# A change to a kernel

A Trainium2 kernel in raw Bass. Each change is traced through the code before it is run; then its result is given, and at the end why.

## The inputs

The reference program's inputs, by name, type and shape:

~~~text
L0_attn_a_x: float32 [16, 512, 256]
L0_attn_a_in_proj_w: float32 [256, 1024]
L0_attn_a_in_proj_b: float32 [1024]
L0_attn_a_conv_w: float32 [512, 1, 4]
L0_attn_a_conv_b: float32 [512]
L0_attn_a_x_proj_w: float32 [512, 544]
L0_attn_a_x_proj_b: float32 [544]
L0_attn_a_dt_proj_w: float32 [16, 512]
L0_attn_a_dt_proj_b: float32 [512]
L0_attn_a_D: float32 [512]
L0_attn_a_out_proj_w: float32 [512, 256]
L0_attn_a_out_proj_b: float32 [256]
L0_attn_b_w_q: float32 [256, 256]
L0_attn_b_w_k: float32 [256, 256]
L0_attn_b_w_v: float32 [256, 256]
L0_ffn_Wr: float32 [256, 8]
L0_ffn_W1: float32 [8, 256, 1024]
L0_ffn_b1: float32 [8, 1024]
L0_ffn_W2: float32 [8, 1024, 256]
L0_ffn_b2: float32 [8, 256]
~~~

## The kernel

This version passes the check below. Parts that the changes do not touch are left out, as marked.

~~~python
from contextlib import ExitStack
import numpy as np
import concourse.bass as bass
from concourse import mybir
ACT = mybir.ActivationFunctionType
ALU = mybir.AluOpType
AX = mybir.AxisListType
F32 = mybir.dt.float32
BF16 = mybir.dt.bfloat16
F32R = mybir.dt.float32r
U32 = mybir.dt.uint32
P = 128
B, T, C = 16, 512, 256
NT, NC = T // P, C // P
DI, NS, DC = 512, 16, 4
ND = DI // P
E, H, K = 8, 1024, 2
NH = H // P
CAP = int(T / E * 1.25)
HALF = B // 2
ROWS = HALF * CAP
NR = ROWS // P
SLOTS = 2 * E * ROWS
EPS = 1e-5
FAR = float(2 * SLOTS)
# ... lines 26 to 30 left out
DEEP = 4
ADDED = (5, 9, 17, 18, 19, 20, 21, 22, 23, 26, 27)
XW = DI + 48
class Count:
    def __init__(self, sem, per, ahead=0):
        self.sem, self.per, self.ahead = sem, per, ahead
    def grant(self, eng):
        eng.sem_inc(self.sem, self.per * self.ahead)
    def at(self, row, n):
        value = (row + self.ahead) * self.per + n
        return max(value, 0) if isinstance(value, int) else value
LOGITS = 1
MASK = LOGITS + 2 * NT + 2
# ... lines 44 to 53 stand in the diff
        self.below, self.e8 = sb("r_below", [P, NT, 8]), sb("r_e8", [P, NT, 8])
        self.esum, self.einv = sb("r_esum", [P, NT]), sb("r_einv", [P, NT])
        self.prob = sb("r_prob", [P, NT, K])
        self.mpos, self.pos = sb("r_mpos", [P, NT, K, E]), sb("r_pos", [P, NT, K])
        self.keep, self.cpos = sb("r_keep", [P, NT, K]), sb("r_cpos", [P, NT, K])
        self.slot, self.dead = sb("r_slot", [P, NT, K]), sb("r_dead", [P, NT, K])
        self.send = sb("r_send", [P, NT * K], U32)
        self.steps = Count(sem("r_steps"), ROUTE_STEPS)
        self.held = Count(sem("r_held"), 1)
        self.x_mm, self.x_ev = Count(sem("r_x_mm"), NC), Count(sem("r_x_ev"), NC)
        self.l_mm, self.p_mm = Count(sem("r_l_mm"), 1), Count(sem("r_p_mm"), 1)
        self.mask_ready = Count(sem("r_mask_ready"), 1)
        self.below_ready, self.e8_ready = Count(sem("r_below_ready"), 1), Count(sem("r_e8_ready"), 1)
        self.done = Count(sem("r_done"), 1)
        self.pool_held = Count(sem("r_pool_held"), 1)
        self.sent = Count(sem("r_sent"), 16 * NT * K)
class Norm:
    def __init__(self, sb, sem, k, name):
        self.k = k
        self.stats, self.ln = sb(name + "_stats", [P, NT, 6]), sb(name + "_ln", [P, 6, NT])
        self.steps = Count(sem(name + "_steps"), NT + 6)
        self.rstd_ready = Count(sem(name + "_rstd_ready"), 1)
        self.ready = Count(sem(name + "_ready"), NT)
def norm_stats(dve, n, x, row):
    done = n.steps
# ... lines 79 to 84 left out
    dve.tensor_tensor(diff, me, mo, ALU.subtract).then_inc(done.sem, 1)
    dve.scalar_tensor_tensor(sq, m2e, C * EPS, m2o, ALU.add, ALU.add).then_inc(done.sem, 1)
# ... lines 87 to 90 left out
    dve.scalar_tensor_tensor(var, sq, 1.0 / C, diff, ALU.mult, ALU.add).then_inc(done.sem, 1)
def norm_rstd(pool, n, row):
    pool.wait_ge(n.steps.sem, n.steps.at(row, NT + 6))
    pool.tensor_tensor(n.ln[:, 5, :], n.ln[:, 4, :], n.k.minus_half[:], ALU.pow).then_inc(n.rstd_ready.sem, 1)
def norm_apply(dve, n, x, xn, row):
    dve.wait_ge(n.rstd_ready.sem, n.rstd_ready.at(row, 1))
# ... lines 97 to 109 stand in the diff
    act.wait_ge(r.l_mm.sem, r.l_mm.at(row - 1, 1))
    act.activation(r.xnT[:, k, :], r.xbanks[k], ACT.Copy).then_inc(r.x_ev.sem, 1)
def route_logits(pe, r, row):
    pe.wait_ge(r.x_ev.sem, r.x_ev.at(row, NC))
    pe.wait_ge(r.done.sem, r.done.at(row - 1, 1))
    for j in range(NT):
        for k in range(NC):
            mm = pe.matmul(r.lbank[:, j * E:(j + 1) * E], r.xnT[:, k, j * P:(j + 1) * P], r.k.w_router[:, k, :],
                           start=(k == 0), stop=(k == NC - 1))
    mm.then_inc(r.l_mm.sem, 1)
def route_best(dve, r, row):
    done = r.steps
    dve.wait_ge(r.l_mm.sem, r.l_mm.at(row, 1))
    dve.tensor_copy(r.logits[:], r.lbank[:, 0:NT * E].rearrange("p (j e) -> p j e", e=E)).then_inc(done.sem, 1)
# ... lines 124 to 132 left out
    dve.tensor_tensor(r.below[:], r.best[:], r.best[:, :, 0:1].to_broadcast([P, NT, 8]),
                      ALU.subtract).then_inc(r.below_ready.sem, 1)
# ... lines 135 to 145 left out
def route_places(pe, r, row):
    pe.wait_ge(r.mask_ready.sem, r.mask_ready.at(row, 1))
    for j in range(NT):
        for i in range(j + 1):
            mm = pe.matmul(r.pbank[:, j * E:(j + 1) * E], r.k.ones[:] if i < j else r.k.earlier[:], r.maskb[:, i, :],
                           start=(i == 0), stop=(i == j))
    mm.then_inc(r.p_mm.sem, 1)
def route_slots(dve, r, row):
    done = r.steps
# ... lines 155 to 159 left out
    places = r.pbank[:, 0:NT * E].rearrange("p (j e) -> p j e", e=E).unsqueeze(2).to_broadcast([P, NT, K, E])
# ... lines 161 to 172 left out
    base = r.k.row_base[:, bass.ds(row, 1)].unsqueeze(2).to_broadcast([P, NT, K])
    dve.wait_ge(done.sem, done.at(row, PLACES + 6))
    dve.tensor_tensor(r.slot[:], r.slot[:], base, ALU.add).then_inc(done.sem, 1)
    share = r.k.share[:, bass.ds(row, 1), :].rearrange("p a (j k) -> p (a j) k", k=K)
    fetch = r.k.fetch[:, bass.ds(row, 1), :].rearrange("p a (j k) -> p (a j) k", k=K)
# ... lines 178 to 191 stand in the diff
def columns(ap):
    return ap.rearrange("(m p) -> p m", p=P)
def build_kit(nc, ctx, w):
    k = Kit()
    def sb(name, shape, dt=F32):
        return ctx.enter_context(nc.sbuf_tensor(name, shape, dt))
    def sem(name):
        return ctx.enter_context(nc.semaphore(name))
    k.ident, k.identb = sb("ident", [P, P]), sb("identb", [P, P], BF16)
    k.earlier, k.ones = sb("earlier", [P, P], BF16), sb("ones", [P, P], BF16)
    k.future = sb("future", [P, T], BF16)
# ... lines 203 to 206 left out
    k.share, k.fetch = sb("share", [P, B, NT * K]), sb("fetch", [P, B, NT * K], U32)
    k.zero = sb("zero", [P, 4 * C])
    def dram(name, shape):
        return nc.dram_tensor(name, shape, F32, kind="Internal").ap()
    k.slots, k.results = dram("slots", (SLOTS, C)), dram("results", (SLOTS, C))
    k.x1, k.x3 = dram("x_after_mamba", (B, T, C)), dram("x_after_attention", (B, T, C))
    k.b_rows = dram("b_rows", (2, NS, T))
    made, shaped, loaded = sem("made"), sem("shaped"), sem("kit_loaded")
    with nc.Block() as block:
        @block.gpsimd
        def _(pool):
            for t, v in ((k.ident, 0.0), (k.identb, 0.0), (k.earlier, 0.0), (k.ones, 1.0), (k.future, 0.0),
# ... lines 219 to 221 left out
            for t in (k.ident, k.identb):
                pool.affine_select(out=t[:], in_=t[:], compare_op=ALU.not_equal, fill=1.0, base=0,
# ... lines 224 to 234 left out
        def _(sp):
            sp.dma_start(k.w_router[:], w["Wr"].rearrange("(k p) e -> p k e", p=P)).then_inc(loaded, 16)
            for turn in range(2 * E):
                sp.dma_start(k.b1[:, turn, :], columns(w["b1"][turn % E])).then_inc(loaded, 16)
            sp.wait_ge(loaded, 16 * (1 + 2 * E))
    return k
def mamba_phase(nc, k, w):
    with ExitStack() as ctx:
        def sb(name, shape, dt=F32):
            return ctx.enter_context(nc.sbuf_tensor(name, shape, dt))
        def sem(name):
            return ctx.enter_context(nc.semaphore(name))
# ... lines 247 to 251 left out
        xt, xnT = sb("xt", [P, NT, C]), sb("xnT", [P, NC, T])
        norm = Norm(sb, sem, k, "norm")
# ... lines 254 to 261 left out
        ys = ctx.enter_context(nc.psum_tensor("ys", [P, ND, T], F32))
        ring = ctx.enter_context(nc.psum_tensor("ring", [P, 2, T], F32))
        ob = ctx.enter_context(nc.psum_tensor("ob", [P, 2, T], F32))
        tail_of_xc = xc[:, :, DC - 1:]
        r = Router(sb, sem, k, [ob[:, 0, :], ob[:, 1, :]], ob[:, 0, :], ob[:, 1, :])
        loaded, cleared, dt_cleared, halved = sem("loaded"), sem("cleared"), sem("dt_cleared"), sem("halved")
        bias_one, zeroed = sem("bias_one"), sem("zeroed")
        x_ld, x1_ld, x1_st = Count(sem("x_ld"), 16), Count(sem("x1_ld"), 16), Count(sem("x1_st"), 16)
# ... lines 270 to 272 left out
        TJ, IJ, SJ = 0, NC, NC + ND
        DJ = SJ + 2
        UJ = [SJ + 1] + [DJ + ND + m for m in range(ND - 1)]
# ... lines 276 to 290 left out
        def load_consts(sp):
            ws = [(w_in[:], w["in_proj_w"].rearrange("(k p) n -> p k n", p=P)),
# ... lines 293 to 300 left out
            for dst, src in ws:
                sp.dma_start(dst, src).then_inc(loaded, 16)
            sp.wait_ge(dt_cleared, 1)
            sp.dma_start(w_dt[0:NS, :], w["dt_proj_w"]).then_inc(loaded, 16)
            sp.dma_start(w_dt[NS:NS + 1, :], w["dt_proj_b"].rearrange("(a n) -> a n", a=1)).then_inc(loaded, 16)
            sp.wait_ge(bias_one, 2)
            sp.dma_start(b_db[0:NS, :], w["x_proj_b"][0:NS].rearrange("(n a) -> n a", a=1)).then_inc(loaded, 16)
            sp.dma_start(b_db[32:48, :], w["x_proj_b"][NS:2 * NS].rearrange("(n a) -> n a", a=1)).then_inc(loaded, 16)
        def load_x(sp, row):
            sp.wait_ge(job_mm.sem, job_mm.at(row - 1, TJ + NC))
            sp.dma_start(xt[:], w["x"][row].rearrange("(j p) c -> p j c", p=P)).then_inc(x_ld.sem, 16)
        def load_x1(sp, row):
            sp.wait_ge(r.norm.ready.sem, r.norm.ready.at(row - 1, NT))
# ... lines 314 to 340 left out
        def input_step(pool, row, par, s):
            g, dt, part = step_of(s)
# ... lines 343 to 349 left out
        def turned(act, row, par, c):
            act.wait_ge(job_mm.sem, job_mm.at(row, TJ + c + 1))
            act.activation(xnT[:, c, :], ring[:, (par + TJ + c) % 2, :], ACT.Copy).then_inc(job_ev.sem, 1)
# ... lines 353 to 400 left out
        def decay_step(act, row, par, s):
            g, dt, part = step_of(s)
# ... lines 403 to 463 left out
        def turn(pe, row, par, c):
            bank = job_bank(pe, row, par, TJ + c)
            pe.wait_ge(norm.ready.sem, norm.ready.at(row, NT))
            for j in range(NT):
                mm = pe.transpose(bank[:, j * P:(j + 1) * P], xt[:, j, c * P:(c + 1) * P], k.ident[:])
            mm.then_inc(job_mm.sem, 1)
        def in_proj(pe, row, par, job, m):
            bank = job_bank(pe, row, par, job)
            pe.wait_ge(job_ev.sem, job_ev.at(row, TJ + NC))
            for c in range(NC):
                mm = pe.matmul(bank, w_in[:, c, m * P:(m + 1) * P], xnT[:, c, :], start=(c == 0), stop=(c == NC - 1))
            mm.then_inc(job_mm.sem, 1)
        def x_proj_small(pe, row, par, half):
            bank = job_bank(pe, row, par, SJ) if half == 0 else ring[:, (par + SJ) % 2, :]
            pe.wait_ge(xc_ready.sem, xc_ready.at(row, (half + 1) * ND // 2))
            for d in range(half * ND // 2, (half + 1) * ND // 2):
                mm = pe.matmul(bank[0:48, :], w_x[:, d, DI:], hx[:, d, :], start=(d == 0), stop=(d == ND - 1))
            if half == 1:
                mm.then_inc(job_mm.sem, 1)
        def x_proj(pe, row, par, m, half):
            bank = job_bank(pe, row, par, UJ[m]) if half == 0 else ring[:, (par + UJ[m]) % 2, :]
            for d in range(half * ND // 2, (half + 1) * ND // 2):
                mm = pe.matmul(bank, w_x[:, d, m * P:(m + 1) * P], hx[:, d, :], start=(d == 0), stop=(d == ND - 1))
            if half == 1:
                mm.then_inc(job_mm.sem, 1)
        def dt_proj(pe, row, par, m):
            bank = job_bank(pe, row, par, DJ + m)
            pe.wait_ge(job_ev.sem, job_ev.at(row, SJ + 1))
            pe.matmul(bank, w_dt[:, m * P:(m + 1) * P], db[0:32, :], start=True, stop=True).then_inc(job_mm.sem, 1)
        def sum_step(pe, row, s):
            g, dt, part = step_of(s)
# ... lines 495 to 501 left out
            for i in range(terms):
                mm = pe.matmul(ys[:, dt, :], k.ident[:], hs[:, s % DEEP, i, :], start=(g == 0 and part == 0 and i == 0),
                               stop=(g == NG - 1 and part == GN // SN - 1 and i == terms - 1))
            mm.then_inc(summed.sem, 1)
        def out_proj(pe, row, par, j):
# ... lines 507 to 510 left out
            for d in range(ND):
                mm = pe.matmul(ob[:, h, q * C:(q + 1) * C], sz[:, par, d, j * P:(j + 1) * P], w_out[:, d, :],
# ... lines 513 to 523 left out
        def is_row(row, n):
            return isinstance(row, int) and row == n
# ... lines 526 to 529 left out
        with nc.Block() as block:
# ... lines 531 to 637 left out
            def _(dve):
                dve.wait_ge(loaded, 16 * CONSTS)
# ... lines 640 to 644 left out
                def first_part(row, par, s):
                    if s == 0:
                        dve.wait_ge(x_ld.sem, x_ld.at(row, 16))
# ... lines 648 to 698 left out
            def _(pe):
                pe.wait_ge(loaded, 16 * CONSTS)
# ... lines 701 to 719 left out
                def one_row(row, par):
                    for s in range(STEPS):
# ... lines 722 to 724 left out
                        if not first(row):
# ... lines 726 to 728 left out
                            if s == 21:
                                for c in range(NC):
                                    route_transpose(pe, r, row - 1, c)
# ... lines 732 to 740 left out
                for c in range(NC):
                    route_transpose(pe, r, B - 1, c)
                route_logits(pe, r, B - 1)
                route_places(pe, r, B - 1)
class Mixer:
    def __init__(self, sb, sem, name, k, copies, ahead, first=0):
        self.k, self.copies, self.first = k, copies, first
        self.index = sb(name + "_index", [P, copies, NT * K], U32)
        self.got, self.share = sb(name + "_got", [P, copies, NT * K, C]), sb(name + "_share", [P, NT * K])
        self.index_ready = Count(sem(name + "_index_ready"), 1)
# ... lines 751 to 778 stand in the diff
            return ctx.enter_context(nc.sbuf_tensor(f"{name}_{n}", shape, dt))
        def sem(n):
            return ctx.enter_context(nc.semaphore(f"{name}_{n}"))
        TURNS = 2 * E
        HN = 2
        HW = ROWS // HN
        TJ = 3
        WP = 4
        HB = 4
        w1, w2 = sb("w1", [P, 2, NC, H]), sb("w2", [P, NH, C])
        w1_hi, w1_lo = (sb(n, [P, 2, NC, H], F32R) for n in ("w1_hi", "w1_lo"))
        w2_hi, w2_lo = (sb(n, [P, 2, NH, C], F32R) for n in ("w2_hi", "w2_lo"))
        b1, b2 = sb("b1", [P, 2, NH]), sb("b2", [P, 2, C])
        rows = sb("rows", [P, 2, NR, C])
# ... lines 793 to 795 left out
        y = sb("y", [P, 2, NR, C])
        tbank = ctx.enter_context(nc.psum_tensor(name + "_tbank", [P, 2, 512], F32))
        hbank = ctx.enter_context(nc.psum_tensor(name + "_hbank", [P, 4, 512], F32))
        ybank = ctx.enter_context(nc.psum_tensor(name + "_ybank", [P, 2, 512], F32))
        if out is not None:
            xa, xo = sb("xa", [P, 2, NT, C]), sb("xo", [P, 2, NT, C])
            mixer = Mixer(sb, sem, "mix", k, 1, 1)
            x_ld = [Count(sem(f"x_ld{i}"), 16) for i in range(2)]
            xo_st = [Count(sem(f"xo_st{i}"), 16, ahead=1) for i in range(2)]
        w1_loaded, w2_loaded = [Count(sem(f"w1_loaded{i}"), 16) for i in range(2)], Count(sem("w2_loaded"), 16)
        loaded = [Count(sem(f"loaded{i}"), 32) for i in range(2)]
        w_hi, w_lo = Count(sem("w_hi"), 2 * WP), Count(sem("w_lo"), 2 * WP, ahead=2)
        stored, y_free = Count(sem("stored"), 16), Count(sem("y_free"), 1)
        b1_ready = Count(sem("b1_ready"), 1)
        t_mm, t_hi, t_lo = Count(sem("t_mm"), TJ), Count(sem("t_hi"), TJ), Count(sem("t_lo"), TJ, ahead=1)
# ... lines 811 to 813 left out
        def load(sp, turn, par, e):
            sp.wait_ge(w_lo.sem, w_lo.at(turn - 2, WP))
            sp.dma_start(w1[:, par], w["W1"][e].rearrange("(k p) h -> p k h", p=P)).then_inc(w1_loaded[par].sem, 16)
            sp.wait_ge(y_ev.sem, y_ev.at(turn - 2, NR))
            for dst, src in ((rows[:, par], k.slots[bass.ds(turn * ROWS, ROWS)].rearrange("(r p) c -> p r c", p=P)),
                             (b2[:, par], w["b2"][e].partition_broadcast(P))):
                sp.dma_start(dst, src).then_inc(loaded[par].sem, 16)
            sp.wait_ge(w_lo.sem, w_lo.at(turn - 1, 2 * WP))
# ... lines 822 to 828 left out
        def weight_high(act, turn, pair, par, piece):
            if piece == 0:
                act.wait_ge(w1_loaded[par].sem, w1_loaded[par].at(pair, 16))
            elif piece == WP:
                act.wait_ge(w2_loaded.sem, w2_loaded.at(turn, 16))
            act.wait_ge(y_mm.sem, y_mm.at(turn - 2, NR))
            full, high, low = weight_piece(piece, par)
            act.activation(high, full, ACT.Copy).then_inc(w_hi.sem, 1)
        def weight_low(pool, turn, par, piece):
            pool.wait_ge(w_hi.sem, w_hi.at(turn, piece + 1))
            full, high, low = weight_piece(piece, par)
            pool.tensor_tensor(low, full, high.bitcast(F32), ALU.subtract).then_inc(w_lo.sem, 1)
        def turn_rows(pe, turn, pair, par, jobs):
            if 0 in jobs:
                pe.wait_ge(loaded[par].sem, loaded[par].at(pair, 32))
            for job in jobs:
                if job < 2:
                    pe.wait_ge(t_lo.sem, t_lo.at(turn - 1, TJ - job))
                    for r in range(4):
                        mm = pe.transpose(tbank[:, job, r * P:(r + 1) * P], rows[:, par, r, job * P:(job + 1) * P],
                                          k.ident[:])
                else:
                    pe.wait_ge(t_lo.sem, t_lo.at(turn, 1))
                    for c in range(NC):
                        mm = pe.transpose(tbank[:, 0, c * P:(c + 1) * P], rows[:, par, 4, c * P:(c + 1) * P], k.ident[:])
                mm.then_inc(t_mm.sem, 1)
# ... lines 855 to 858 left out
        def turned_high(act, turn, jobs=range(TJ)):
            for job in jobs:
                act.wait_ge(t_mm.sem, t_mm.at(turn, job + 1))
                high, bank = turned_part(rowsT_hi, job)
                act.activation(high, bank, ACT.Copy).then_inc(t_hi.sem, 1)
        def turned_low(dve, turn, jobs=range(TJ)):
            for job in jobs:
                dve.wait_ge(t_hi.sem, t_hi.at(turn, job + 1))
                high, bank = turned_part(rowsT_hi, job)
                low, bank = turned_part(rowsT_lo, job)
                dve.tensor_tensor(low, bank, high.bitcast(F32), ALU.subtract).then_inc(t_lo.sem, 1)
        def first_product(pe, turn, par):
            for m in range(NH):
                for n in range(HN):
                    job = m * HN + n
                    if job == 0:
                        pe.wait_ge(t_lo.sem, t_lo.at(turn, TJ))
                        pe.wait_ge(w_lo.sem, w_lo.at(turn, WP))
                    pe.wait_ge(h_ev.sem, h_ev.at(turn, job - 3))
                    for c in range(NC):
                        ws, rs = slice(m * P, (m + 1) * P), slice(n * HW, (n + 1) * HW)
                        pe.matmul(hbank[:, job % 4, 0:HW], w1_hi[:, par, c, ws], rowsT_hi[:, c, rs], start=(c == 0), stop=False)
                        pe.matmul(hbank[:, job % 4, 0:HW], w1_hi[:, par, c, ws], rowsT_lo[:, c, rs], start=False, stop=False)
                        mm = pe.matmul(hbank[:, job % 4, 0:HW], w1_lo[:, par, c, ws], rowsT_hi[:, c, rs], start=False,
                                       stop=(c == NC - 1))
                    mm.then_inc(h_mm.sem, 1)
# ... lines 885 to 891 left out
        def split_hidden(dve, turn, m):
# ... lines 893 to 895 left out
            dve.tensor_tensor(hT_lo[:, m, :], h[:, m % HB, :], hT_hi[:, m, :].bitcast(F32),
                              ALU.subtract).then_inc(h_lo.sem, 1)
        def second_product(pe, turn, par, parts):
            if 0 in parts:
                pe.wait_ge(w_lo.sem, w_lo.at(turn, 2 * WP))
            for r in parts:
                pe.wait_ge(y_ev.sem, y_ev.at(turn, r - 1))
                for m in range(NH):
                    if r == 0:
                        pe.wait_ge(h_lo.sem, h_lo.at(turn, m + 1))
                    bank, rs = ybank[:, (par + r) % 2, 0:C], slice(r * P, (r + 1) * P)
                    pe.matmul(bank, hT_hi[:, m, rs], w2_hi[:, par, m, :], start=(m == 0), stop=False)
                    pe.matmul(bank, hT_hi[:, m, rs], w2_lo[:, par, m, :], start=False, stop=False)
                    mm = pe.matmul(bank, hT_lo[:, m, rs], w2_hi[:, par, m, :], start=False, stop=(m == NH - 1))
# ... lines 910 to 923 left out
        def load_x(sp, row, nth, par):
            sp.wait_ge(mixer.steps.sem, mixer.steps.at(row - 2, 1 + NT * K))
            sp.dma_start(xa[:, par], k.x3[bass.ds(row, 1)].rearrange("a (j p) c -> p (a j) c", p=P)).then_inc(x_ld[par].sem, 16)
        def mix_row(dve, row, nth, par):
            dve.wait_ge(x_ld[par].sem, x_ld[par].at(nth, 16))
            dve.wait_ge(xo_st[par].sem, xo_st[par].at(nth - 1, 16))
            mix(dve, mixer, row, row, 0, xa[:, par], xo[:, par])
        def store_row(sp, row, par):
            sp.wait_ge(mixer.steps.sem, mixer.steps.at(row, 1 + NT * K))
            sp.dma_start(out[bass.ds(row, 1)].rearrange("a (j p) c -> p (a j) c", p=P), xo[:, par]).then_inc(xo_st[par].sem, 16)
# ... lines 934 to 946 left out
        with nc.Block() as block:
# ... lines 948 to 984 left out
            def _(act):
# ... lines 986 to 991 left out
                def one_turn(turn, next_pair, par, row):
                    act.activation(b1[:, par, :], k.b1[:, bass.ds(turn, 1), :].rearrange("p a m -> p (a m)"),
                                   ACT.Copy).then_inc(b1_ready.sem, 1)
# ... lines 995 to 1003 left out
            def _(dve):
# ... lines 1005 to 1010 left out
                def one_turn(turn, next_pair, par, row):
                    for m in range(NH):
                        split_hidden(dve, turn, m)
                    if not last(turn):
                        turned_low(dve, turn + 1, range(TJ - 1))
                    second_bias(dve, turn, par, range(2))
                    if not last(turn):
                        turned_low(dve, turn + 1, range(TJ - 1, TJ))
# ... lines 1019 to 1023 left out
            def _(pool):
                w_lo.grant(pool)
                for piece in range(2 * WP):
                    weight_low(pool, 0, 0, piece)
                def one_turn(turn, next_pair, par, row):
                    if not last(turn):
                        for piece in range(WP):
                            weight_low(pool, turn + 1, 1 - par, piece)
                    if mixes(row):
                        pool.wait_ge(stored.sem, stored.at(turn - 1, 16))
                        mix_fetch(pool, mixer, row, row, 0)
                    if not last(turn):
                        for piece in range(WP, 2 * WP):
                            weight_low(pool, turn + 1, 1 - par, piece)
# ... lines 1038 to 1040 left out
def attention_phase(nc, k, w):
    with ExitStack() as ctx:
        def sb(name, shape, dt=F32):
            return ctx.enter_context(nc.sbuf_tensor("a_" + name, shape, dt))
        def sem(name):
            return ctx.enter_context(nc.semaphore("a_" + name))
# ... lines 1047 to 1053 stand in the diff
        total, inverse = sb("total", [P, NT]), sb("inverse", [P, NT])
        x3 = sb("x3", [P, NT, C])
        ring = ctx.enter_context(nc.psum_tensor("a_ring", [P, 2, T], F32))
# ... lines 1057 to 1082 stand in the diff
            dve.wait_ge(max_ready.sem, max_ready.at(row, 2 * i + 1))
            dve.tensor_scalar(bias[:, i:i + 1], top[:, i:i + 1], -GAMMA, None, ALU.mult).then_inc(max_ready.sem, 1)
        def add_attention(dve, row, par, i):
            dve.wait_ge(exp_ready.sem, exp_ready.at(row, i + 1))
            dve.reciprocal(inverse[:, i:i + 1], total[:, i:i + 1]).then_inc(inv_ready.sem, 1)
            dve.wait_ge(inv_ready.sem, inv_ready.at(row, i + 1))
            dve.wait_ge(x3_st.sem, x3_st.at(row - 1, 16))
            dve.wait_ge(o_mm.sem, o_mm.at(row, i + 1))
            dve.scalar_tensor_tensor(x3[:, i, :], obank[:, i % 2, 0:C], inverse[:, i:i + 1], x2[:, par, i, :],
                                     ALU.mult, ALU.add).then_inc(x3_ready.sem, 1)
        def probs_turned(act, row, i):
# ... lines 1094 to 1097 left out
                act.wait_ge(o_mm.sem, o_mm.at(row, i - 1))
            act.activation(prT[:, i % 2, 0:(i + 1) * P], tbank[:, i % 2, 0:(i + 1) * P], ACT.Copy).then_inc(p_ev.sem, 1)
        def qkv_copy(act, row, job):
            act.wait_ge(qkv_mm.sem, qkv_mm.at(row, job + 1))
# ... lines 1102 to 1110 stand in the diff
                act.wait_ge(p_mm.sem, p_mm.at(row - 1, i + 3))
            else:
                act.wait_ge(p_mm.sem, p_mm.at(row, i - 1))
            act.wait_ge(x3_ready.sem, x3_ready.at(row - 1, NT))
            act.activation(pr[:, i % 2, 0:(i + 1) * P], sbank[:, i % 2, 0:(i + 1) * P], ACT.Exp, bias=bias[:, i:i + 1],
                           scale=GAMMA, accum_out=total[:, i:i + 1]).then_inc(exp_ready.sem, 1)
        def bank_of(job):
            return job % 2 if job < 2 * NC else 1
        def qkv(pe, row, job):
            if job < 2:
                pe.wait_ge(t_ev.sem, t_ev.at(row, NC))
            else:
                pe.wait_ge(qkv_ev.sem, qkv_ev.at(row, job if job > 2 * NC else job - 1))
# ... lines 1124 to 1140 stand in the diff
                pe.wait_ge(qkv_ev.sem, qkv_ev.at(row, 2 * NC))
            if i < 2:
                pe.wait_ge(exp_ready.sem, exp_ready.at(row - 1, i + 3))
            else:
                pe.wait_ge(exp_ready.sem, exp_ready.at(row, i - 1))
            bank = sbank[:, i % 2, :]
            pe.matmul(bank[:, 0:(i + 1) * P], k.identb[:], k.future[:, T - (i + 1) * P:], start=True, stop=False)
            for c in range(NC):
                mm = pe.matmul(bank[:, 0:(i + 1) * P], qT[:, c, i * P:(i + 1) * P], kT[:, c, 0:(i + 1) * P], start=False,
                               stop=(c == NC - 1))
            mm.then_inc(s_mm.sem, 1)
        def turn(pe, row, c):
            pe.wait_ge(norm.ready.sem, norm.ready.at(row, NT))
            pe.wait_ge(qkv_ev.sem, qkv_ev.at(row - 1, QKV))
            if c == 0:
                pe.wait_ge(r.steps.sem, r.steps.at(row - 2, PLACES))
            for j in range(NT):
                mm = pe.transpose(ring[:, c, j * P:(j + 1) * P], xn[:, j, c * P:(c + 1) * P], k.ident[:])
            mm.then_inc(t_mm.sem, 1)
        def turn_probs(pe, row, i):
# ... lines 1161 to 1165 left out
            for j in range(i + 1):
                mm = pe.transpose(tbank[:, i % 2, j * P:(j + 1) * P], pr[:, i % 2, j * P:(j + 1) * P], k.ident[:])
            mm.then_inc(p_mm.sem, 1)
        def values(pe, row, i):
# ... lines 1170 to 1176 left out
            for j in range(i + 1):
                mm = pe.matmul(obank[:, i % 2, 0:C], prT[:, i % 2, j * P:(j + 1) * P], v[:, j, :], start=(j == 0),
                               stop=(j == i))
            mm.then_inc(o_mm.sem, 1)
# ... lines 1181 to 1188 left out
        def is_row(row, n):
            return isinstance(row, int) and row == n
        with nc.Block() as block:
            @block.sync
            def _(sp):
                load_x(sp, 0)
                for t, n in ((wq, "w_q"), (wk, "w_k"), (wv, "w_v")):
                    sp.dma_start(t[:], w[n].rearrange("(k p) n -> p k n", p=P)).then_inc(loaded, 16)
                load_x(sp, 1)
                def one_row(row, par):
                    if not (is_row(row, B - 2) or is_row(row, B - 1)):
# ... lines 1200 to 1202 left out
                sp.wait_ge(x3_st.sem, x3_st.at(B - 1, 16))
            @block.gpsimd
            def _(pool):
                mix_fetch(pool, mixer, 0, 0, 0)
                norm_rstd(pool, norm, 0)
                mix_fetch(pool, mixer, 1, 1, 0)
# ... lines 1209 to 1228 stand in the diff
                    probs(act, row, 0)
                    probs(act, row, 1)
                    qkv_copy(act, row, 2 * NC)
                    if not is_row(row, 0):
# ... lines 1233 to 1235 left out
                    qkv_copy(act, row, 2 * NC + 1)
                    probs_turned(act, row, 1)
                    probs_turned(act, row, 2)
                    probs(act, row, 3)
# ... lines 1240 to 1246 stand in the diff
                        route_turned(act, r, row, c)
                rows(act, one_row)
                route_exp(act, r, B - 1)
            @block.vector
# ... lines 1251 to 1264 stand in the diff
                    if not is_row(row, B - 1):
                        norm_stats(dve, norm, x2[:, 1 - par], row + 1)
                    row_max(dve, row, 3)
# ... lines 1268 to 1280 stand in the diff
            @block.tensor
# ... lines 1282 to 1288 stand in the diff
                    scores(pe, row, 0)
                    scores(pe, row, 1)
                    if not is_row(row, 0):
                        route_logits(pe, r, row - 1)
                    qkv(pe, row, 2 * NC)
                    if not is_row(row, 0):
# ... lines 1295 to 1305 left out
                    if not is_row(row, B - 1):
# ... lines 1307 to 1309 left out
                    if not is_row(row, B - 1):
                        for job in range(2 * NC):
                            qkv(pe, row + 1, job)
                    for c in range(NC):
                        if is_row(row, B - 1):
# ... lines 1315 to 1321 stand in the diff
def combine_phase(nc, k, out):
    with ExitStack() as ctx:
        def sb(name, shape, dt=F32):
            return ctx.enter_context(nc.sbuf_tensor("c_" + name, shape, dt))
        def sem(name):
            return ctx.enter_context(nc.semaphore("c_" + name))
        xa, xo = sb("xa", [P, 2, NT, C]), sb("xo", [P, 2, NT, C])
        mixer = Mixer(sb, sem, "mix", k, 2, 2, first=HALF)
        x_ld = [Count(sem(f"x_ld{i}"), 16) for i in range(2)]
        stored = [Count(sem(f"stored{i}"), 16, ahead=1) for i in range(2)]
        with nc.Block() as block:
            @block.sync
            def _(sp):
                with sp.Fori(0, HALF // 2) as pair:
                    for par in range(2):
                        turn = 2 * pair + par
                        sp.wait_ge(mixer.steps.sem, mixer.steps.at(turn - 2, 1 + NT * K))
                        sp.dma_start(xa[:, par], k.x3[bass.ds(turn + HALF, 1)].rearrange("a (j p) c -> p (a j) c", p=P)) \
                            .then_inc(x_ld[par].sem, 16)
            @block.gpsimd
            def _(pool):
                with pool.Fori(0, HALF // 2) as pair:
                    for par in range(2):
                        mix_fetch(pool, mixer, 2 * pair + par + HALF, pair, par)
            @block.vector
            def _(dve):
                mixer.steps.grant(dve)
                with dve.Fori(0, HALF // 2) as pair:
                    for par in range(2):
                        dve.wait_ge(x_ld[par].sem, x_ld[par].at(pair, 16))
# ... lines 1352 to 1354 left out
            def _(act):
                for par in range(2):
                    stored[par].grant(act)
                with act.Fori(0, HALF // 2) as pair:
                    for par in range(2):
                        turn = 2 * pair + par
                        act.wait_ge(mixer.steps.sem, mixer.steps.at(turn, 1 + NT * K))
# ... lines 1362 to 1392 left out
~~~

## The check

Each version is built for the chip and then run in the instruction-level simulator with its race detector on. The run must end, and the outputs must be finite and agree with the reference within bounds. A version can fail by a data race, a semaphore race, a deadlock, NaN or inf, wrong values, a read of memory that it has not written, or a refusal by the build. The simulator fills memory that was never written with NaN and refuses most reads of bytes that still belong to an earlier tile. The race detector takes semaphore waits and drains, with what follows from them, as order. Queue order serves between TensorE's matmuls and transposes, except in the row-tile case below; on another engine it does not order a compute instruction's write after an earlier compute instruction's read, whatever the distance. It also counts as data races, when nothing orders them, two engines on one PSUM bank and 32-partition quadrant, reads included; two matmuls from different row tiles of one tiling mode into one bank and quadrant; and two Pool instructions in which different Q7 cores both read or both write the same 16 partitions, the cores being counted from each operand's start partition. A wait on an engine's compute instruction covers its earlier compute instructions. Most reads of SBUF or PSUM bytes last written under another tensor's name are refused, padding included.

## Change 1, to the kernel above

~~~diff
--- before.py
+++ after.py
@@ -44,10 +44,11 @@
 PLACES = MASK + 3
 ROUTE_STEPS = PLACES + 9
 class Router:
-    def __init__(self, sb, sem, k, xbanks, lbank, pbank):
+    def __init__(self, sb, sem, k, xbanks, lbank, pbank, copies=1):
+        self.copies = copies
         self.k, self.xbanks, self.lbank, self.pbank = k, xbanks, lbank, pbank
         self.norm = Norm(sb, sem, k, "r_norm")
-        self.xn, self.xnT = sb("r_xn", [P, NT, C]), sb("r_xnT", [P, NC, T])
+        self.xn, self.xnT = sb("r_xn", [P, copies, NT, C]), sb("r_xnT", [P, NC, T])
         self.logits, self.best = sb("r_logits", [P, NT, E]), sb("r_best", [P, NT, 8])
         self.which, self.whichf = sb("r_which", [P, NT, 8], U32), sb("r_whichf", [P, NT, K])
         self.mask, self.maskb = sb("r_mask", [P, NT, K, E]), sb("r_maskb", [P, NT, E], BF16)
@@ -97,13 +98,13 @@
     for j in range(NT):
         dve.tensor_scalar(xn[:, j, :], x[:, j, :], n.ln[:, 3, j:j + 1], n.ln[:, 5, j:j + 1],
                           ALU.subtract, ALU.mult).then_inc(n.ready.sem, 1)
-def route_norm(dve, r, x, row):
-    dve.wait_ge(r.sent.sem, r.sent.at(row - 1, 16 * NT * K))
-    norm_apply(dve, r.norm, x, r.xn, row)
-def route_transpose(pe, r, row, k):
+def route_norm(dve, r, x, row, copy=0):
+    dve.wait_ge(r.sent.sem, r.sent.at(row - r.copies, 16 * NT * K))
+    norm_apply(dve, r.norm, x, r.xn[:, copy], row)
+def route_transpose(pe, r, row, k, copy=0):
     pe.wait_ge(r.norm.ready.sem, r.norm.ready.at(row, NT))
     for j in range(NT):
-        mm = pe.transpose(r.xbanks[k][:, j * P:(j + 1) * P], r.xn[:, j, k * P:(k + 1) * P], r.k.ident[:])
+        mm = pe.transpose(r.xbanks[k][:, j * P:(j + 1) * P], r.xn[:, copy, j, k * P:(k + 1) * P], r.k.ident[:])
     mm.then_inc(r.x_mm.sem, 1)
 def route_turned(act, r, row, k):
     act.wait_ge(r.x_mm.sem, r.x_mm.at(row, k + 1))
@@ -178,14 +179,15 @@
     dve.tensor_tensor(share, r.prob[:], r.keep[:], ALU.mult).then_inc(done.sem, 1)
     dve.wait_ge(done.sem, done.at(row, PLACES + 7))
     dve.tensor_copy(fetch, r.slot[:]).then_inc(done.sem, 1)
+    dve.wait_ge(r.sent.sem, r.sent.at(row - 1, 16 * NT * K))
     dve.tensor_tensor(r.send[:].rearrange("p (j k) -> p j k", k=K), r.slot[:], r.dead[:],
                       ALU.add).then_inc(r.done.sem, 1)
-def route_send(pool, r, row, n):
+def route_send(pool, r, row, n, copy=0):
     if n == 0:
         pool.wait_ge(r.done.sem, r.done.at(row, 1))
         pool.sem_inc(r.pool_held.sem, 1)
     pool.indirect_dma_start(
-        r.k.slots, bass.IndirectOffsetOnAxis(ap=r.send[:, n:n + 1], axis=0), r.xn[:, n // K, :], None,
+        r.k.slots, bass.IndirectOffsetOnAxis(ap=r.send[:, n:n + 1], axis=0), r.xn[:, copy, n // K, :], None,
         bounds_check=SLOTS - 1, oob_is_err=False).then_inc(r.sent.sem, 16)
 class Kit:
     pass
@@ -751,28 +753,36 @@
         self.pool_held = sem(name + "_pool_held")
         self.fetched = [Count(sem(f"{name}_fetched{i}"), 16 * NT * K) for i in range(copies)]
         self.steps = Count(sem(name + "_steps"), 1 + NT * K, ahead)
-def mix_fetch(pool, x, row, nth, copy):
+def mix_fetch(pool, x, row, nth, copy, parts=range(NT * K)):
     turn = row - x.first
+    if 0 in parts:
+        mix_index(pool, x, row, turn, copy)
+    for s in parts:
+        pool.indirect_dma_start(x.got[:, copy, s, :], None, x.k.results,
+                                bass.IndirectOffsetOnAxis(ap=x.index[:, copy, s:s + 1], axis=0),
+                                bounds_check=SLOTS - 1, oob_is_err=False).then_inc(x.fetched[copy].sem, 16)
+def mix_index(pool, x, row, turn, copy):
     pool.wait_ge(x.steps.sem, x.steps.at(turn - x.copies, 1 + NT * K))
     pool.tensor_copy(x.index[:, copy, :], x.k.fetch[:, bass.ds(row, 1), :].rearrange("p a s -> p (a s)")) \
         .then_inc(x.index_ready.sem, 1)
     pool.wait_ge(x.index_ready.sem, x.index_ready.at(turn, 1))
     pool.sem_inc(x.pool_held, 1)
-    for s in range(NT * K):
-        pool.indirect_dma_start(x.got[:, copy, s, :], None, x.k.results,
-                                bass.IndirectOffsetOnAxis(ap=x.index[:, copy, s:s + 1], axis=0),
-                                bounds_check=SLOTS - 1, oob_is_err=False).then_inc(x.fetched[copy].sem, 16)
-def mix(dve, x, row, nth, copy, base, out):
+def mix(dve, x, row, nth, copy, base, out, choices=range(K)):
     done, turn = x.steps, row - x.first
-    dve.tensor_copy(x.share[:], x.k.share[:, bass.ds(row, 1), :].rearrange("p a s -> p (a s)")).then_inc(done.sem, 1)
-    dve.wait_ge(x.fetched[copy].sem, x.fetched[copy].at(nth, 16 * NT * K))
-    for kk in range(K):
+    if 0 in choices:
+        mix_shares(dve, x, row, nth, copy)
+    for kk in choices:
         dve.wait_ge(done.sem, done.at(turn, 1 + kk * NT))
         for j in range(NT):
             at = j * K + kk
             dve.scalar_tensor_tensor(out[:, j, :], x.got[:, copy, at, :], x.share[:, at:at + 1],
                                      (base if kk == 0 else out)[:, j, :], ALU.mult, ALU.add).then_inc(done.sem, 1)
-    dve.wait_ge(done.sem, done.at(turn, 1 + NT * K))
+    if K - 1 in choices:
+        dve.wait_ge(done.sem, done.at(turn, 1 + NT * K))
+def mix_shares(dve, x, row, nth, copy):
+    done = x.steps
+    dve.tensor_copy(x.share[:], x.k.share[:, bass.ds(row, 1), :].rearrange("p a s -> p (a s)")).then_inc(done.sem, 1)
+    dve.wait_ge(x.fetched[copy].sem, x.fetched[copy].at(nth, 16 * NT * K))
 def experts_phase(nc, k, w, name, out=None):
     with ExitStack() as ctx:
         def sb(n, shape, dt=F32):
@@ -1047,7 +1057,9 @@
         GAMMA = 1.0 / float(np.sqrt(np.float32(C)))
         wq, wk, wv = (sb(n, [P, NC, C]) for n in ("wq", "wk", "wv"))
         xa, x2 = sb("xa", [P, NT, C]), sb("x2", [P, 2, NT, C])
-        xn, xnT = sb("xn", [P, NT, C]), sb("xnT", [P, NC, T])
+        wq_hi, wk_hi, wv_hi, wq_lo, wk_lo, wv_lo = (sb(n, [P, NC, C], F32R) for n in (
+            "wq_hi", "wk_hi", "wv_hi", "wq_lo", "wk_lo", "wv_lo"))
+        xn, xnT_hi, xnT_lo = sb("xn", [P, NT, C]), sb("xnT_hi", [P, NC, T], F32R), sb("xnT_lo", [P, NC, T], F32R)
         qT, kT, v = sb("qT", [P, NC, T]), sb("kT", [P, NC, T]), sb("v", [P, NT, C])
         top, bias = sb("top", [P, NT]), sb("bias", [P, NT])
         pr, prT = sb("pr", [P, 2, T]), sb("prT", [P, 2, T])
@@ -1057,26 +1069,29 @@
         sbank = ctx.enter_context(nc.psum_tensor("a_sbank", [P, 2, T], F32))
         tbank = ctx.enter_context(nc.psum_tensor("a_tbank", [P, 2, T], F32))
         obank = ctx.enter_context(nc.psum_tensor("a_obank", [P, 2, T], F32))
-        r = Router(sb, sem, k, [ring[:, 0, :], ring[:, 1, :]], ring[:, 0, :], ring[:, 0, P:])
+        r = Router(sb, sem, k, [ring[:, 0, :], ring[:, 1, :]], ring[:, 0, :], ring[:, 0, P:], copies=2)
         mixer = Mixer(sb, sem, "mix", k, 1, 0)
         norm = Norm(sb, sem, k, "norm")
         loaded = sem("loaded")
         x_ld, x3_st = Count(sem("x_ld"), 16), Count(sem("x3_st"), 16)
-        t_mm, t_ev = Count(sem("t_mm"), NC), Count(sem("t_ev"), NC)
+        w_hi, w_lo = sem("w_hi"), sem("w_lo")
+        t_mm, t_hi, t_ev = Count(sem("t_mm"), NC), Count(sem("t_hi"), NC), Count(sem("t_ev"), NC)
         QKV = 6
         qkv_mm, qkv_ev = Count(sem("qkv_mm"), QKV), Count(sem("qkv_ev"), QKV)
         s_mm, max_ready, exp_ready = Count(sem("s_mm"), NT), Count(sem("max_ready"), 2 * NT), Count(sem("exp_ready"), NT)
         p_mm, p_ev = Count(sem("p_mm"), NT), Count(sem("p_ev"), NT)
         o_mm, inv_ready, x3_ready = Count(sem("o_mm"), NT), Count(sem("inv_ready"), NT), Count(sem("x3_ready"), NT)
+        NEXT_NORM, LAST_NORM = 0, 7
         def load_x(sp, row):
             sp.wait_ge(mixer.steps.sem, mixer.steps.at(row - 1, 1 + NT * K))
             sp.dma_start(xa[:], k.x1[row].rearrange("(j p) c -> p j c", p=P)).then_inc(x_ld.sem, 16)
         def store_x3(sp, row):
             sp.wait_ge(x3_ready.sem, x3_ready.at(row, NT))
             sp.dma_start(k.x3[row].rearrange("(j p) c -> p j c", p=P), x3[:]).then_inc(x3_st.sem, 16)
-        def add_ffn(dve, row, par):
-            dve.wait_ge(x_ld.sem, x_ld.at(row, 16))
-            mix(dve, mixer, row, row, 0, xa, x2[:, par])
+        def add_ffn(dve, row, par, choices=range(K)):
+            if 0 in choices:
+                dve.wait_ge(x_ld.sem, x_ld.at(row, 16))
+            mix(dve, mixer, row, row, 0, xa, x2[:, par], choices)
         def row_max(dve, row, i):
             dve.wait_ge(s_mm.sem, s_mm.at(row, i + 1))
             dve.tensor_reduce(top[:, i:i + 1], sbank[:, i % 2, 0:(i + 1) * P], AX.X, ALU.max).then_inc(max_ready.sem, 1)
@@ -1102,9 +1117,18 @@
             dst = (qT[:, job, :] if job < NC else kT[:, job - NC, :] if job < 2 * NC
                    else v[:, 2 * (job - 2 * NC):2 * (job - 2 * NC) + 2, :].rearrange("p j c -> p (j c)"))
             act.activation(dst, ring[:, bank_of(job), :], ACT.Copy).then_inc(qkv_ev.sem, 1)
-        def turned(act, row, c):
+        def weight_high(act, nth, w_hi_tile, w_tile):
+            act.wait_ge(loaded, 48)
+            act.activation(w_hi_tile[:], w_tile[:], ACT.Copy).then_inc(w_hi, 1)
+        def weight_low(dve, nth, w_lo_tile, w_hi_tile, w_tile):
+            dve.wait_ge(w_hi, nth + 1)
+            dve.tensor_tensor(w_lo_tile[:], w_tile[:], w_hi_tile[:].bitcast(F32), ALU.subtract).then_inc(w_lo, 1)
+        def turned_high(act, row, c):
             act.wait_ge(t_mm.sem, t_mm.at(row, c + 1))
-            act.activation(xnT[:, c, :], ring[:, c, :], ACT.Copy).then_inc(t_ev.sem, 1)
+            act.activation(xnT_hi[:, c, :], ring[:, c, :], ACT.Copy).then_inc(t_hi.sem, 1)
+        def turned_low(dve, row, c):
+            dve.wait_ge(t_hi.sem, t_hi.at(row, c + 1))
+            dve.tensor_tensor(xnT_lo[:, c, :], ring[:, c, :], xnT_hi[:, c, :].bitcast(F32), ALU.subtract).then_inc(t_ev.sem, 1)
         def probs(act, row, i):
             act.wait_ge(max_ready.sem, max_ready.at(row, 2 * (i + 1)))
             if i < 2:
@@ -1124,17 +1148,22 @@
             if job == 2 * NC:
                 pe.wait_ge(qkv_ev.sem, qkv_ev.at(row, job))
                 pe.wait_ge(r.x_ev.sem, r.x_ev.at(row - 1, NC))
+            bank = ring[:, bank_of(job), :]
             if job < 2 * NC:
-                wt, m = (wq, wk)[job // NC], job % NC
+                w_hi, w_lo, m = ((wq_hi, wq_lo), (wk_hi, wk_lo))[job // NC] + (job % NC,)
                 for c in range(NC):
-                    mm = pe.matmul(ring[:, bank_of(job), :], wt[:, c, m * P:(m + 1) * P], xnT[:, c, :], start=(c == 0),
-                                   stop=(c == NC - 1))
+                    ws = slice(m * P, (m + 1) * P)
+                    pe.matmul(bank, w_hi[:, c, ws], xnT_hi[:, c, :], start=(c == 0), stop=False)
+                    pe.matmul(bank, w_hi[:, c, ws], xnT_lo[:, c, :], start=False, stop=False)
+                    mm = pe.matmul(bank, w_lo[:, c, ws], xnT_hi[:, c, :], start=False, stop=(c == NC - 1))
             else:
                 for q in range(2):
-                    j = 2 * (job - 2 * NC) + q
+                    ts = slice((2 * (job - 2 * NC) + q) * P, (2 * (job - 2 * NC) + q + 1) * P)
                     for c in range(NC):
-                        mm = pe.matmul(ring[:, bank_of(job), q * C:(q + 1) * C], xnT[:, c, j * P:(j + 1) * P], wv[:, c, :],
-                                       start=(c == 0), stop=(c == NC - 1))
+                        part = bank[:, q * C:(q + 1) * C]
+                        pe.matmul(part, xnT_hi[:, c, ts], wv_hi[:, c, :], start=(c == 0), stop=False)
+                        pe.matmul(part, xnT_hi[:, c, ts], wv_lo[:, c, :], start=False, stop=False)
+                        mm = pe.matmul(part, xnT_lo[:, c, ts], wv_hi[:, c, :], start=False, stop=(c == NC - 1))
             mm.then_inc(qkv_mm.sem, 1)
         def scores(pe, row, i):
             if i == 0:
@@ -1209,20 +1238,23 @@
                 def one_row(row, par):
                     if not (is_row(row, B - 2) or is_row(row, B - 1)):
                         mix_fetch(pool, mixer, row + 2, row + 2, 0)
-                    if not is_row(row, B - 1):
-                        norm_rstd(pool, norm, row + 1)
-                    if not is_row(row, 0):
-                        for n in range(NT * K):
-                            route_send(pool, r, row - 1, n)
-                    norm_rstd(pool, r.norm, row)
+                    for n in range(NT * K):
+                        if n == NEXT_NORM and not is_row(row, B - 1):
+                            norm_rstd(pool, norm, row + 1)
+                        if n == LAST_NORM:
+                            norm_rstd(pool, r.norm, row)
+                        if not is_row(row, 0):
+                            route_send(pool, r, row - 1, n, 1 - par)
                 rows(pool, one_row)
                 for n in range(NT * K):
-                    route_send(pool, r, B - 1, n)
+                    route_send(pool, r, B - 1, n, 1)
                 pool.wait_ge(r.sent.sem, r.sent.at(B - 1, 16 * NT * K))
             @block.scalar
             def _(act):
+                for nth, tiles in enumerate(((wq_hi, wq), (wk_hi, wk), (wv_hi, wv))):
+                    weight_high(act, nth, *tiles)
                 for c in range(NC):
-                    turned(act, 0, c)
+                    turned_high(act, 0, c)
                 for job in range(2 * NC):
                     qkv_copy(act, 0, job)
                 def one_row(row, par):
@@ -1240,7 +1272,7 @@
                     probs_turned(act, row, 3)
                     if not is_row(row, B - 1):
                         for c in range(NC):
-                            turned(act, row + 1, c)
+                            turned_high(act, row + 1, c)
                         for job in range(2 * NC):
                             qkv_copy(act, row + 1, job)
                     for c in range(NC):
@@ -1251,14 +1283,19 @@
             def _(dve):
                 add_ffn(dve, 0, 0)
                 norm_stats(dve, norm, x2[:, 0], 0)
+                for nth, tiles in enumerate(((wq_lo, wq_hi, wq), (wk_lo, wk_hi, wk), (wv_lo, wv_hi, wv))):
+                    weight_low(dve, nth, *tiles)
                 norm_apply(dve, norm, x2[:, 0], xn, 0)
-                add_ffn(dve, 1, 1)
+                for c in range(NC):
+                    turned_low(dve, 0, c)
+                add_ffn(dve, 1, 1, range(1))
                 def one_row(row, par):
                     row_max(dve, row, 0)
                     row_max(dve, row, 1)
+                    if not is_row(row, B - 1):
+                        add_ffn(dve, row + 1, 1 - par, range(1, K))
                     if not is_row(row, 0):
                         route_best(dve, r, row - 1)
-                    if not is_row(row, 0):
                         route_slots(dve, r, row - 1)
                     row_max(dve, row, 2)
                     add_attention(dve, row, par, 0)
@@ -1268,13 +1305,17 @@
                     if not is_row(row, B - 1):
                         dve.wait_ge(t_mm.sem, t_mm.at(row, NC))
                         norm_apply(dve, norm, x2[:, 1 - par], xn, row + 1)
-                    for i in range(1, NT):
-                        add_attention(dve, row, par, i)
+                    add_attention(dve, row, par, 1)
+                    add_attention(dve, row, par, 2)
+                    if not is_row(row, B - 1):
+                        for c in range(NC):
+                            turned_low(dve, row + 1, c)
+                    add_attention(dve, row, par, 3)
                     dve.wait_ge(x3_ready.sem, x3_ready.at(row, NT))
                     norm_stats(dve, r.norm, x3, row)
-                    route_norm(dve, r, x3, row)
+                    route_norm(dve, r, x3, row, par)
                     if not (is_row(row, B - 2) or is_row(row, B - 1)):
-                        add_ffn(dve, row + 2, par)
+                        add_ffn(dve, row + 2, par, range(1))
                 rows(dve, one_row)
                 route_best(dve, r, B - 1)
                 route_slots(dve, r, B - 1)
@@ -1282,7 +1323,7 @@
             def _(pe):
                 for c in range(NC):
                     turn(pe, 0, c)
-                pe.wait_ge(loaded, 48)
+                pe.wait_ge(w_lo, 3)
                 for job in range(2 * NC):
                     qkv(pe, 0, job)
                 def one_row(row, par):
@@ -1315,7 +1356,7 @@
                             pe.wait_ge(r.steps.sem, r.steps.at(row - 1, PLACES))
                         else:
                             pe.wait_ge(qkv_ev.sem, qkv_ev.at(row + 1, 2 * NC - 1 + c))
-                        route_transpose(pe, r, row, c)
+                        route_transpose(pe, r, row, c, par)
                 rows(pe, one_row)
                 route_logits(pe, r, B - 1)
                 route_places(pe, r, B - 1)
~~~

### Trace

1. The diff, in order.
- Router gains `copies`; `r_xn` becomes [P, copies, NT, C].
- `route_norm` waits on `sent` for `row - r.copies`; norm, transpose and send take `copy`.
- `route_slots` gains a `sent` wait before it writes `r.send`.
- `mix_fetch` takes `parts` and calls `mix_index`; `mix` takes `choices` and calls `mix_shares`.
- Attention gets F32R high and low tiles for wq, wk, wv and xnT, and semaphores `w_hi`, `w_lo`, `t_hi`; its router uses two copies.
- `add_ffn` is split. `weight_high`, `weight_low`, `turned_high` and `turned_low` are new, and `qkv` makes three products per chunk.
- Pool moves `norm_rstd` among the sends. ACT, DVE and PE orders follow.

2. Mamba use. With copies=1, `route_norm` waits `sent.at(row - 1, 128)` as before and writes `r.xn[:, 0]`, a [P, NT, C] view. The new wait in `route_slots` has the same value that `route_norm` of that row asked for, so it adds no new dependency. Row 0 gives max(-128+128, 0) = 0.

3. Can `route_norm` in attention overwrite a copy still being sent? Row 5 writes copy 1, last used by row 3, and waits for sent >= (3+1)*128 = 512. Could row 4's sends fill that count while one of row 3's is missing? Row 4's sends need `r.done` of row 4. DVE increments it after `dve.wait_ge(r.sent.sem, r.sent.at(row - 1, 16 * NT * K))`, which for row 4 is 512. So all of row 3 has landed before any row 4 send is issued, and only one row's sends are ever in flight. The PE transposes of row 3 precede its logits, slots and sends, so they are covered too.

4. `r.send` used to be protected by the stronger wait in `route_norm`. It is now protected directly: row 4's write follows sent >= 512. Row 1 waits for 128 and row 15 for 1920. Parities: Pool sends row-1 with `1 - par`, DVE norms with `par`, PE transposes with `par`, and B-1 = 15 uses 1. All agree.

5. Pool order and deadlock. At row 5, Pool fetches for row 7, takes rstd of norm row 6 at n=0, issues sends 0 to 6 of row 4, then `norm_rstd(r.norm, 5)`, then send 7. Does DVE reach the router statistics of row 5 without send 7 of row 4? `route_norm(5)` needs only row 3. `route_slots(5)`, in DVE's row 6, needs send 7, which Pool issues right after that rstd. In row 0 no sends exist and both rstds still run. For row 15, the final `route_slots(15)` needs row 14's sends, all issued in Pool's row 15. No cycle appears.

6. Split mix. `mixer.steps` gives 9 per row: one share copy, four for choice 0, four for choice 1. Before the loop `add_ffn(1, range(1))` reaches 9+5 = 14; row 0 runs choice 1 after `done.at(1, 5)` = 14 and ends at 18. In row 5, choice 1 of row 6 runs, then choice 0 of row 7 at the end. In row 13 choice 0 of row 15 runs, in row 14 its choice 1; row 15 runs neither. Each row gets both halves once.

7. Is anything of the half-finished mix overwritten? `load_x`, `mix_index` and the next fetch wait for the full 9, so `xa`, `index` and `got` stay. `x.share` is rewritten only after the end wait of choice 1. Choice 0 of row 7 writes `x2[:, par]` after the x3_ready wait, which covers attention's reads of row 5. Statistics for row 6 come after choice 1 and its end wait.

8. Fetch deadlock. Pool's row 5 fetch for row 7 needs steps of row 6 full, produced in DVE's row 5 after `row_max` 0 and 1 and before `route_best`. The fetched wait for row 6 was already taken in row 4. At the start, Pool's fetch for row 2 waits for 18, reached in DVE row 0; before it Pool has already issued rstd 0 and fetch 1. This closes.

9. Weights. Three loads give `loaded` 48. ACT waits 48, writes the three high tiles, and `w_hi` reaches 3. DVE waits nth+1, subtracts the bitcast high from the full tile, and `w_lo` reaches 3. PE waits `w_lo` 3, which covers the ACT writes through DVE's waits. In `qkv` the names `w_hi, w_lo` become locals holding tiles; the semaphores are used only in other functions. The tuple `(wq_hi, wq_lo) + (m,)` unpacks into three.

10. Turned rows. ACT writes `xnT_hi` from ring bank c and increments `t_hi`. DVE waits for c+1, reads that same bank and increments `t_ev`, so ACT and DVE reads of one bank are ordered; ACT on bank 1 beside DVE on bank 0 uses different banks. The Trainium skill's PSUM page makes even two reads of one bank and quadrant collide, so this wait matters. `qkv` jobs 0 and 1 wait for `t_ev` 2 before they overwrite the ring. The DVE subtraction has one PSUM input and an SBUF output, within that page's limit.

11. Are `xnT_hi` and `xnT_lo` rewritten under PE? `turn(row + 1)` waits for `qkv_ev.at(row, QKV)`, six evacuations, so every product has finished before t_mm and both writers.

12. Can `turned_low(row + 1)`, placed before `add_attention(row, 3)`, stall? It needs ACT's `turned_high`, behind `probs_turned(row, 3)`. That needs PE's turning of piece 3 and o_mm at 2, neither of which requires attention piece 3. PE's turn needs the norm already applied. Parts of PE's order are left out, but `qkv(row + 1)` precedes route transposes and nothing printed makes `turned_high` wait for piece 3. At row 0 the order weight_low, norm_apply, turned_low also meets no cycle.

13. Products. Start is set on hi*hi of c=0 and stop on the third term of c=1; the V group at columns 256:512 starts after group 0 is complete, so clearing bits loses nothing. For V, activations are stationary, and the terms hi*hi, hi*lo, lo*hi omit only lo*lo. Both operands are F32R throughout. Output width is 512 or 256, one bank.

14. Space. Growth is 12 KiB of weight tiles, 4 KiB of low rows and 4 KiB of router copy. The printed attention tensors stay near 100 KiB per partition, well below about 208. PSUM is unchanged.

15. Forecast: no fault found on the printed lines. The riskiest access is the DVE write of `r.xn[:, copy]` while the other copy's sends are in flight. It is closed by the `sent` wait placed before the `r.send` write and `r.done`. A remaining doubt is the unprinted PE order around `values`.

Verdict before the run: it passes the check (chance of passing: 88 in 100).

### Result

The version passed the check.

## Why change 1 passed

A near version failed with a data race:

~~~text
RaceCondition: Single-core race (core 0)
WRITE(a_r_send) without proper synchronization with prior op READ(a_r_send) that updates a_r_sent to 1680, but this WRITE only waited on a_r_sent >= 1664.
Prior Instruction I-10840 :  PL DMACopy out=[dt.float32@slots_set:[[256, 10240], [1, 256]]] in=[dt.float32@a_r_xn_set+1024:[[2048, 128], [1, 256]], dt.uint32@a_r_send_set:[[8, 128], [1, 1]], R[Pool_val_10239_10838]] queue=qPoolDynamic mode=Copy oob_is_err=False cce_op=AluOpType.bypass single_packet=False ant_dge_precooked=False  update:S[a_r_sent]+=16
[cut]
~~~

From that version to this one (the hunks that bear on the fault; 4 others are left out):

~~~diff
--- before.py
+++ after.py
@@ -180,4 +180,5 @@
     dve.wait_ge(done.sem, done.at(row, PLACES + 7))
     dve.tensor_copy(fetch, r.slot[:]).then_inc(done.sem, 1)
+    dve.wait_ge(r.sent.sem, r.sent.at(row - 1, 16 * NT * K))
     dve.tensor_tensor(r.send[:].rearrange("p (j k) -> p j k", k=K), r.slot[:], r.dead[:],
                       ALU.add).then_inc(r.done.sem, 1)
~~~

The tightest place is `r.send`, the offset table that the eight scatter DMAs of a row still read after Pool has issued them. Before the change `route_norm` waited for `r.sent.at(row - 1, ...)`, and the later write of `r.send` on the same engine inherited that. With `copies=2` it waits only for `row - r.copies`. The line that keeps the write right is the one before the add in `route_slots`: `dve.wait_ge(r.sent.sem, r.sent.at(row - 1, 16 * NT * K))`.

The near version lacks it, and its message fits exactly. Each row adds 128 to `a_r_sent`. The 1664 that was waited for is 13 * 128, which is `route_norm` of row 14 asking for row 12. The read that reaches 1680 is 1664 + 16, the first send of row 13; `a_r_xn_set+1024` is copy 1, an odd row. So row 14's write could land while row 13's sends still read their offsets. With the line, row 14 asks for 14 * 128 = 1792.

The same line holds up `r.done`, so only one row's sends are in flight. The count in `route_norm` therefore cannot be filled by a younger row. The rule comes from the message; the Trainium skill's DMA page on shared semaphores supports it.

On a chip. No chip run of this version is shown, and a pass in the simulator leaves that open.

The trace in hindsight. The forecast was right. Step 4 decided it: it saw that `route_norm` had stopped guarding `r.send` and named the direct wait, with 512, 128 and 1920 for rows 4, 1 and 15, all of which recount correctly. Step 3 adds why the two-copy count is sound. Step 15 put `r.xn[:, copy]` first in risk, while the near run broke on `r.send`; the same line serves both. Step 12 rested partly on left-out lines of `probs_turned` and of the PE order, and step 15 left `values` open; the pass settles both for the simulator.

To carry over. When a buffer gets a second copy and its reuse wait is loosened by one row, look for single-copy buffers that relied on the old wait, such as the offset table of an indirect DMA, and check that each has its own wait for the previous row's full count.
